# Attention phase: in-place staging of the transposed normalised tiles for batches 1 to 3, and the waits of their fetches and stores

A Trainium2 kernel in raw Bass, reviewed for correctness before it was run.

## The reference

~~~python
import numpy as np
import jax
import jax.numpy as jnp
def _softmax(x, axis=-1):
    return jax.nn.softmax(x, axis=axis)
def _gelu(x):
    return jax.nn.gelu(x, approximate=True)
def _silu(x):
    return jax.nn.silu(x)
def _sigmoid(x):
    return jax.nn.sigmoid(x)
def _layernorm(x, axis=-1, eps=1e-05):
    m = jnp.mean(x, axis=axis, keepdims=True)
    v = jnp.var(x, axis=axis, keepdims=True)
    return (x - m) / jnp.sqrt(v + eps)
def _scatter_add(tgt, idx, src, axis=0):
    return tgt.at[idx].add(src)
def _segment_sum(src, seg, n):
    return jax.ops.segment_sum(src, seg, n)
kernel_name = 'mk_decoder_preln_d1_seqx_r2_4d5424'
def setup_inputs(seed: int=0):
    np.random.seed(seed)
    _w = jnp.asarray
    def _rec_inputs():
        import jax
        import jax.numpy as jnp
        _rk = jax.random.key(seed)
        x = 7.22e-05 + 1 * jax.random.normal(jax.random.fold_in(_rk, 1), (4, 1024, 512), jnp.float32)
        _lenS = 1024 - jax.random.randint(jax.random.fold_in(_rk, 7), (4,), 0, max(1, 1024 // 4) + 1, jnp.int32)
        _lenS2 = 64 - jax.random.randint(jax.random.fold_in(_rk, 8), (4,), 0, max(1, 64 // 4) + 1, jnp.int32)
        _ctx_1024P = jax.random.normal(jax.random.fold_in(_rk, 11), (4, 16, 512), jnp.float32)
        _ctx_1024c = jax.random.dirichlet(jax.random.fold_in(_rk, 511), 0.3 * jnp.ones((16,), jnp.float32), (4, 64))
        _ctx_1024t = jnp.einsum('bsk,bkd->bsd', _ctx_1024c, _ctx_1024P)
        _ctx_1024t = _ctx_1024t * jax.lax.rsqrt(jnp.mean(jnp.square(_ctx_1024t)) + 1e-12) * 0.953939
        ctx_1024 = 2.81802e-05 + 1.00001 * (_ctx_1024t + 0.3 * jax.random.normal(jax.random.fold_in(_rk, 611), (4, 64, 512), jnp.float32))
        return (x, ctx_1024)
    x, ctx_1024 = _rec_inputs()
    def _L0_attn_setup():
        import jax, jax.numpy as jnp
        import numpy as np
        NUM_HEADS = 16
        HEAD_DIM = 64
        NEG_INF = -1000000000.0
        def rotary_embedding(x, seq_len, head_dim):
            positions = jnp.arange(seq_len)
            dim_pairs = jnp.arange(0, head_dim, 2)
            freqs = 1.0 / 10000.0 ** (dim_pairs / head_dim)
            angles = positions[:, None] * freqs[None, :]
            cos = jnp.cos(angles)[:, None, :]
            sin = jnp.sin(angles)[:, None, :]
            x1 = x[..., ::2]
            x2 = x[..., 1::2]
            out1 = x1 * cos - x2 * sin
            out2 = x1 * sin + x2 * cos
            return jnp.stack([out1, out2], axis=-1).reshape(x.shape)
        key = jax.random.key(seed)
        k1, k2, k3 = jax.random.split(key, 3)
        batch, seq_len, embed_dim = (2, 1024, 512)
        x = jax.random.normal(k1, (batch, seq_len, embed_dim), dtype=jnp.float32)
        W_qkv = jax.random.normal(k2, (embed_dim, 3 * NUM_HEADS * HEAD_DIM), dtype=jnp.float32) * 0.02
        W_out = jax.random.normal(k3, (NUM_HEADS * HEAD_DIM, embed_dim), dtype=jnp.float32) * 0.02
        return {'x': x, 'W_qkv': W_qkv, 'W_out': W_out}
    _L0_attn_all = _L0_attn_setup()
    _L0_attn_in = {k: v for k, v in _L0_attn_all.items() if k in ('W_qkv', 'W_out')}
    del _L0_attn_all
    def _L0_xattn_setup():
        import jax, jax.numpy as jnp
        import numpy as np
        B, T_Q, T_KV, D = (4, 1024, 2048, 512)
        H = 16
        HD = D // H
        EPS_LN = 1e-05
        EPS_NORM = 1e-12
        def _layernorm(x, g, b):
            mu = jnp.mean(x, axis=-1, keepdims=True)
            var = jnp.mean(jnp.square(x - mu), axis=-1, keepdims=True)
            return (x - mu) * jax.lax.rsqrt(var + EPS_LN) * g + b
        key = jax.random.key(seed)
        ks = jax.random.split(key, 12)
        inp = {'query': jax.random.normal(ks[0], (B, T_Q, D), jnp.float32), 'key': jax.random.normal(ks[1], (B, T_KV, D), jnp.float32), 'value': jax.random.normal(ks[2], (B, T_KV, D), jnp.float32), 'Wq': jax.random.normal(ks[3], (D, D), jnp.float32) * 0.02, 'Wk': jax.random.normal(ks[4], (D, D), jnp.float32) * 0.02, 'Wv': jax.random.normal(ks[5], (D, D), jnp.float32) * 0.02, 'Wo': jax.random.normal(ks[6], (D, D), jnp.float32) * 0.01, 'bo': jnp.zeros((D,), jnp.float32), 'Wbeta': jax.random.normal(ks[7], (H, D), jnp.float32) * 0.02, 'bbeta': jnp.zeros((H,), jnp.float32), 'Walpha': jax.random.normal(ks[8], (H, D), jnp.float32) * 0.02, 'balpha': jnp.full((H,), -1.0, jnp.float32), 'gq': jnp.ones((HD,), jnp.float32), 'bq': jnp.zeros((HD,), jnp.float32), 'gk': jnp.ones((HD,), jnp.float32), 'bk': jnp.zeros((HD,), jnp.float32)}
        return inp
    _L0_xattn_all = _L0_xattn_setup()
    _L0_xattn_in = {k: v for k, v in _L0_xattn_all.items() if k in ('Wq', 'Wk', 'Wv', 'Wo', 'bo', 'Wbeta', 'bbeta', 'Walpha', 'balpha', 'gq', 'bq', 'gk', 'bk')}
    del _L0_xattn_all
    def _L0_ffn_setup():
        import jax, jax.numpy as jnp
        import numpy as np
        EMBED = 512
        NUM_EXPERTS = 8
        TOP_K = 2
        key = jax.random.key(seed)
        ks = jax.random.split(key, 6)
        scale = EMBED ** (-0.5)
        return {'x': jax.random.normal(ks[0], (4, 2048, EMBED), jnp.float32), 'router_w': jax.random.normal(ks[1], (EMBED, NUM_EXPERTS), jnp.float32) * scale, 'router_b': jnp.zeros((NUM_EXPERTS,), jnp.float32), 'we_gate': jax.random.normal(ks[2], (NUM_EXPERTS, EMBED, EMBED), jnp.float32) * scale, 'we_up': jax.random.normal(ks[3], (NUM_EXPERTS, EMBED, EMBED), jnp.float32) * scale, 'we_down': jax.random.normal(ks[4], (NUM_EXPERTS, EMBED, EMBED), jnp.float32) * scale}
    _L0_ffn_all = _L0_ffn_setup()
    _L0_ffn_in = {k: v for k, v in _L0_ffn_all.items() if k in ('router_w', 'router_b', 'we_gate', 'we_up', 'we_down')}
    del _L0_ffn_all
    return {'x': x, 'ctx_1024': ctx_1024, 'L0_attn_W_qkv': _L0_attn_in['W_qkv'], 'L0_attn_W_out': _L0_attn_in['W_out'], 'L0_xattn_Wq': _L0_xattn_in['Wq'], 'L0_xattn_Wk': _L0_xattn_in['Wk'], 'L0_xattn_Wv': _L0_xattn_in['Wv'], 'L0_xattn_Wo': _L0_xattn_in['Wo'], 'L0_xattn_bo': _L0_xattn_in['bo'], 'L0_xattn_Wbeta': _L0_xattn_in['Wbeta'], 'L0_xattn_bbeta': _L0_xattn_in['bbeta'], 'L0_xattn_Walpha': _L0_xattn_in['Walpha'], 'L0_xattn_balpha': _L0_xattn_in['balpha'], 'L0_xattn_gq': _L0_xattn_in['gq'], 'L0_xattn_bq': _L0_xattn_in['bq'], 'L0_xattn_gk': _L0_xattn_in['gk'], 'L0_xattn_bk': _L0_xattn_in['bk'], 'L0_ffn_router_w': _L0_ffn_in['router_w'], 'L0_ffn_router_b': _L0_ffn_in['router_b'], 'L0_ffn_we_gate': _L0_ffn_in['we_gate'], 'L0_ffn_we_up': _L0_ffn_in['we_up'], 'L0_ffn_we_down': _L0_ffn_in['we_down']}
def reference(x, ctx_1024, L0_attn_W_qkv, L0_attn_W_out, L0_xattn_Wq, L0_xattn_Wk, L0_xattn_Wv, L0_xattn_Wo, L0_xattn_bo, L0_xattn_Wbeta, L0_xattn_bbeta, L0_xattn_Walpha, L0_xattn_balpha, L0_xattn_gq, L0_xattn_bq, L0_xattn_gk, L0_xattn_bk, L0_ffn_router_w, L0_ffn_router_b, L0_ffn_we_gate, L0_ffn_we_up, L0_ffn_we_down):
    import jax
    import jax.numpy as jnp
    def _L0_attn_ref(x, W_qkv, W_out):
        import jax, jax.numpy as jnp
        import numpy as np
        NUM_HEADS = 16
        HEAD_DIM = 64
        NEG_INF = -1000000000.0
        def rotary_embedding(x, seq_len, head_dim):
            positions = jnp.arange(seq_len)
            dim_pairs = jnp.arange(0, head_dim, 2)
            freqs = 1.0 / 10000.0 ** (dim_pairs / head_dim)
            angles = positions[:, None] * freqs[None, :]
            cos = jnp.cos(angles)[:, None, :]
            sin = jnp.sin(angles)[:, None, :]
            x1 = x[..., ::2]
            x2 = x[..., 1::2]
            out1 = x1 * cos - x2 * sin
            out2 = x1 * sin + x2 * cos
            return jnp.stack([out1, out2], axis=-1).reshape(x.shape)
        batch, seq_len, embed_dim = x.shape
        qkv = jnp.einsum('bse,ef->bsf', x, W_qkv)
        qkv = qkv.reshape(batch, seq_len, 3, NUM_HEADS, HEAD_DIM)
        q, k, v = (qkv[:, :, 0], qkv[:, :, 1], qkv[:, :, 2])
        q = rotary_embedding(q, seq_len, HEAD_DIM)
        k = rotary_embedding(k, seq_len, HEAD_DIM)
        scale = 1.0 / jnp.sqrt(jnp.asarray(HEAD_DIM, dtype=x.dtype))
        scores = jnp.einsum('bqhd,bkhd->bhqk', q, k) * scale
        mask = jnp.tril(jnp.ones((seq_len, seq_len), dtype=bool))[None, None, :, :]
        scores = jnp.where(mask, scores, NEG_INF)
        weights = jax.nn.softmax(scores, axis=-1)
        out = jnp.einsum('bhqk,bkhd->bqhd', weights, v)
        out = out.reshape(batch, seq_len, NUM_HEADS * HEAD_DIM)
        return jnp.einsum('bsf,fe->bse', out, W_out)
    def _L0_xattn_ref(query, key, value, Wq, Wk, Wv, Wo, bo, Wbeta, bbeta, Walpha, balpha, gq, bq, gk, bk):
        import jax, jax.numpy as jnp
        import numpy as np
        B, T_Q, T_KV, D = (4, 1024, 2048, 512)
        H = 16
        HD = D // H
        EPS_LN = 1e-05
        EPS_NORM = 1e-12
        def _layernorm(x, g, b):
            mu = jnp.mean(x, axis=-1, keepdims=True)
            var = jnp.mean(jnp.square(x - mu), axis=-1, keepdims=True)
            return (x - mu) * jax.lax.rsqrt(var + EPS_LN) * g + b
        Bq, Tq, Dm = query.shape
        Tkv = key.shape[1]
        q = (query @ Wq.T).reshape(Bq, Tq, H, HD)
        k = (key @ Wk.T).reshape(Bq, Tkv, H, HD)
        v = (value @ Wv.T).reshape(Bq, Tkv, H, HD)
        q = _layernorm(q, gq, bq)
        k = _layernorm(k, gk, bk)
        k = k / jnp.maximum(jnp.linalg.norm(k, axis=-1, keepdims=True), EPS_NORM)
        beta = jax.nn.sigmoid(key @ Wbeta.T + bbeta)
        alpha = jax.nn.sigmoid(key @ Walpha.T + balpha)
        k_t = jnp.moveaxis(k, 1, 0)
        v_t = jnp.moveaxis(v, 1, 0)
        b_t = jnp.moveaxis(beta, 1, 0)
        a_t = jnp.moveaxis(alpha, 1, 0)
        M0 = jnp.zeros((Bq, H, HD, HD), query.dtype)
        def step(M, inputs):
            kt, vt, bt, at = inputs
            Mk = jnp.einsum('bhij,bhj->bhi', M, kt)
            erase = at[..., None, None] * jnp.einsum('bhi,bhj->bhij', Mk, kt)
            write = bt[..., None, None] * jnp.einsum('bhi,bhj->bhij', vt, kt)
            return (M - erase + write, None)
        M, _ = jax.lax.scan(step, M0, (k_t, v_t, b_t, a_t))
        out = jnp.einsum('bhij,bthj->bthi', M, q).reshape(Bq, Tq, Dm)
        out = out @ Wo.T + bo
        return out
    def _L0_ffn_ref(x, router_w, router_b, we_gate, we_up, we_down):
        import jax, jax.numpy as jnp
        import numpy as np
        EMBED = 512
        NUM_EXPERTS = 8
        TOP_K = 2
        x_shape = x.shape
        x_flat = x.reshape(-1, x_shape[-1])
        num_tokens = x_flat.shape[0]
        router_logits = x_flat @ router_w + router_b
        topk_weights, topk_indices = jax.lax.top_k(router_logits, k=TOP_K)
        topk_weights = jax.nn.softmax(topk_weights, axis=-1)
        token_idx_mesh = jnp.repeat(jnp.arange(num_tokens), TOP_K)
        expert_idx_mesh = topk_indices.reshape(-1)
        sort_permutation = jnp.argsort(expert_idx_mesh)
        sorted_expert_idx = expert_idx_mesh[sort_permutation]
        sorted_token_idx = token_idx_mesh[sort_permutation]
        group_sizes = jnp.bincount(sorted_expert_idx, length=NUM_EXPERTS)
        sorted_tokens = x_flat[sorted_token_idx]
        ff_gate = jax.lax.ragged_dot(sorted_tokens, we_gate, group_sizes)
        ff_up = jax.lax.ragged_dot(sorted_tokens, we_up, group_sizes)
        activated = jax.nn.silu(ff_gate) * ff_up
        ff_out = jax.lax.ragged_dot(activated, we_down, group_sizes)
        sorted_weights = topk_weights.reshape(-1)[sort_permutation]
        ff_out = ff_out * sorted_weights[:, None]
        output_flat = jnp.zeros_like(x_flat).at[sorted_token_idx].add(ff_out)
        return output_flat.reshape(x_shape)
    x = x + _L0_attn_ref(_layernorm(x, axis=-1), L0_attn_W_qkv, L0_attn_W_out)
    x = x + _L0_xattn_ref(_layernorm(x, axis=-1), ctx_1024, ctx_1024, L0_xattn_Wq, L0_xattn_Wk, L0_xattn_Wv, L0_xattn_Wo, L0_xattn_bo, L0_xattn_Wbeta, L0_xattn_bbeta, L0_xattn_Walpha, L0_xattn_balpha, L0_xattn_gq, L0_xattn_bq, L0_xattn_gk, L0_xattn_bk)
    x = x + _L0_ffn_ref(_layernorm(x, axis=-1), L0_ffn_router_w, L0_ffn_router_b, L0_ffn_we_gate, L0_ffn_we_up, L0_ffn_we_down)
    return x
_drawn_inputs = setup_inputs
def setup_inputs(seed=0):
    import zlib
    import numpy as np
    out = dict(_drawn_inputs(seed))
    spreads = {'L0_xattn_bo': (0.0, 0.1),
     'L0_xattn_bbeta': (0.0, 0.1),
     'L0_xattn_balpha': (-1.0, 0.2),
     'L0_xattn_gq': (1.0, 0.2),
     'L0_xattn_bq': (0.0, 0.1),
     'L0_xattn_gk': (1.0, 0.2),
     'L0_xattn_bk': (0.0, 0.1),
     'L0_ffn_router_b': (0.0, 0.1)}
    factors = {}
    for name, (base, spread) in spreads.items():
        noise = np.random.default_rng([zlib.crc32(name.encode()), seed]).standard_normal(out[name].shape)
        drawn = base * np.exp(spread * noise) if base else spread * noise
        out[name] = jnp.asarray(drawn.astype(out[name].dtype))
    for name, factor in factors.items():
        out[name] = (out[name] * factor).astype(out[name].dtype)
    return out
~~~

## The kernel before

This version passed the check below.

Parts that the change does not touch are left out, as marked.

~~~python
from contextlib import ExitStack
import concourse.bass as bass
from concourse import mybir
import numpy as np
F32 = mybir.dt.float32
F32R = mybir.dt.float32r
BF16 = mybir.dt.bfloat16
I32 = mybir.dt.int32
U32 = mybir.dt.uint32
ALU = mybir.AluOpType
ACT = mybir.ActivationFunctionType
AXX = mybir.AxisListType.X
P = 128
B, T, D = 4, 1024, 512
TOK = B * T
NT = TOK // P
ET = D // P
H, HD = 16, 64
SCALE = HD ** -0.5
assert SCALE == 0.125
GH = 4
G = H // GH
QT = T // P
GW = 3 * GH * HD
WCOLS = ET * GW
XH, XD = 16, 32
TC = 64
CT = B * TC // P
NE = 8
BLK = 256
REG = TOK + BLK
NBLK = (2 * TOK) // BLK + NE - 1
NTAB = NBLK + 3
EPS = 1e-5
EPS_NORM = 1e-12
HW = D + 4
C_TOK, C_TOP, C_GAP = D, D + 1, D + 2
CREDIT = 2
MASKED = -1e30
def program(nc, io):
    dram = {}
    def scratch(name, shape, dt):
        dram[name] = nc.dram_tensor("scr_" + name, shape, dt).ap()
# ... lines 44 to 52 left out
    with ExitStack() as keep:
        scan = {
            "k2": keep.enter_context(nc.sbuf_tensor("scan_k", [P, TC, XD], F32)),
            "v2": keep.enter_context(nc.sbuf_tensor("scan_v", [P, TC, XD // 2], F32)),
            "ab": keep.enter_context(nc.sbuf_tensor("scan_ab", [P, 2, TC], F32)),
        }
        early = {
            "xT": keep.enter_context(nc.sbuf_tensor("early_xT", [P, 2, ET, T], F32R)),
            "wq": keep.enter_context(nc.sbuf_tensor("early_wq", [P, 2, ET, 2 * P], F32R)),
            "wv": keep.enter_context(nc.sbuf_tensor("early_wv", [P, 2, ET, GH * HD], F32R)),
# ... lines 63 to 65 left out
    with ExitStack() as keep:
        route = {
            "expert": keep.enter_context(nc.sbuf_tensor("expert", [P, NTAB], F32)),
            "tab": keep.enter_context(nc.sbuf_tensor("tab", [P, 4, NTAB], I32)),
# ... lines 70 to 72 left out
class Room:
# ... lines 74 to 82 left out
    def sb(self, name, shape, dt=F32):
        return self.ctx.enter_context(self.nc.sbuf_tensor(self.name + name, shape, dt))
    def ps(self, name, shape, dt=F32):
        return self.ctx.enter_context(self.nc.psum_tensor(self.name + name, shape, dt))
    def sem(self, name):
        self.sems.append(self.nc.alloc_semaphore(self.name + name))
# ... lines 89 to 107 left out
def context_phase(nc, io, dram, scan, early):
    with Room(nc, "c_") as rm:
        xT, wq, wv = early["xT"], early["wq"], early["wv"]
        xt = rm.sb("xt", [P, QT, D])
        xn = rm.sb("xn", [P, 2, D])
        raw = rm.sb("raw", [P, 2, T])
        bst = rm.sb("bst", [P, 6])
        mv = rm.sb("mv", [P, 2, 2])
        sd = rm.sb("sd", [P, 2])
        rstd = rm.sb("rstd", [P, 2])
# ... lines 118 to 125 left out
        bk = rm.sb("bk", [P, XD])
        ident = rm.sb("ident", [P, P])
        kx = rm.sb("kx", [P, D])
        sq = rm.sb("sq", [P, D])
# ... lines 130 to 141 left out
        s_eps = rm.sem("eps")
        s_x = [rm.sem(f"x{i}") for i in range(2)]
        s_raw = [rm.sem(f"raw{i}") for i in range(2)]
        s_whi = rm.sem("whi")
        s_wlo = rm.sem("wlo")
        s_bn = rm.sem("bn")
        s_mv = rm.sem("mv")
        s_sd = rm.sem("sd")
        s_rstd = rm.sem("rstd")
        s_xn = rm.sem("xn")
        s_xt = rm.sem("xt")
        s_xhi = rm.sem("xhi")
        s_xlo = rm.sem("xlo")
# ... lines 155 to 175 left out
        def _(sp):
            sp.dma_start(ident[:, :], io["ident"]).then_inc(s_id, 16)
            for half in range(2):
                rows = io["x"][half * T // 2:(half + 1) * T // 2, :]
                sp.dma_start(xt[:, half * 4:half * 4 + 4, :], rows.rearrange("(j p) d -> p j d", p=P)
                             ).then_inc(s_x[half], 16)
            sp.dma_start(ctx[:, :, :], io["ctx"].rearrange("(t p) d -> p t d", p=P)).then_inc(s_in, 16)
            for dst, src in ((wk, "wkT"), (wvc, "wvT"), (wg, "wgT")):
# ... lines 184 to 197 left out
        def _(gp):
# ... lines 199 to 201 left out
            for i, w in enumerate((wq, wv)):
                gp.wait_ge(s_whi, i + 1)
                gp.tensor_tensor(w[:, 1, :, :].rearrange("p e n -> p (e n)"), raw[:, i, :],
                                 w[:, 0, :, :].rearrange("p e n -> p (e n)").bitcast(F32),
                                 ALU.subtract).then_inc(s_wlo, 1)
        @block.scalar
        def _(act):
            def ln_scale(t):
                act.wait_ge(s_mv, t + 1)
                act.activation(sd[:, t % 2:t % 2 + 1], mv[:, t % 2, 1:2], ACT.Sqrt, bias=eps[:, 0:1],
                               scale=1.0).then_inc(s_sd, 1)
            act.wait_ge(s_eps, 1)
            ln_scale(0)
            for t in range(QT):
                if t + 1 < QT:
                    ln_scale(t + 1)
                act.wait_ge(s_xt, t + 1)
                act.activation(xT[:, 0, :, t * P:(t + 1) * P],
                               pX[t % 2][:, :].rearrange("p (e t) -> p e t", e=ET), ACT.Copy).then_inc(s_xhi, 1)
# ... lines 221 to 242 left out
        def _(pe):
            pe.wait_ge(s_id, 16)
            for t in range(QT):
# ... lines 246 to 248 left out
                for e in range(ET):
                    mm = pe.transpose(pX[t % 2][:, e * P:(e + 1) * P], xn[:, t % 2, e * P:(e + 1) * P],
                                      ident[:, :])
                mm.then_inc(s_xt, 1)
            pe.wait_ge(s_in, n_in)
            for c in range(CT):
                for e in range(ET):
                    mm = pe.transpose(pT[c][:, e * P:(e + 1) * P], ctx[:, c, e * P:(e + 1) * P], ident[:, :])
                mm.then_inc(s_tr, 1)
            for c in range(CT):
# ... lines 259 to 268 left out
            for c in range(CT):
                pe.wait_ge(s_g3, c + 1)
                pe.wait_ge(s_trc, c + 1)
                pe.transpose(pT[c][0:2 * XH, 0:P], gt[:, c, :], ident[:, :]).then_inc(s_gT, 1)
        @block.vector
        def _(dve):
            ch = Chain(dve, s_dve)
            def stats(t):
                dve.wait_ge(s_x[t // 4], 16)
                dve.bn_stats(bst[:, :], xt[:, t, :]).then_inc(s_bn, 1)
                dve.wait_ge(s_bn, t + 1)
                dve.bn_aggr(mv[:, t % 2, :], bst[:, :]).then_inc(s_mv, 1)
                dve.wait_ge(s_mv, t + 1)
            def normalise(t):
# ... lines 283 to 285 left out
                if t >= 2:
                    dve.wait_ge(s_xt, t - 1)
                dve.tensor_scalar(xn[:, t % 2, :], xt[:, t, :], mv[:, t % 2, 0:1],
                                  rstd[:, t % 2:t % 2 + 1], ALU.subtract, ALU.mult).then_inc(s_xn, 1)
            def low(t):
                dve.wait_ge(s_xhi, t + 1)
                cols = slice(t * P, (t + 1) * P)
                dve.tensor_tensor(xT[:, 1, :, cols], pX[t % 2][:, :].rearrange("p (e t) -> p e t", e=ET),
                                  xT[:, 0, :, cols].bitcast(F32), ALU.subtract).then_inc(s_xlo, 1)
            stats(0)
            for t in range(QT):
# ... lines 297 to 310 left out
            for c in range(CT):
# ... lines 312 to 314 left out
                dve.tensor_tensor(heads(kx[:, :]), heads(pK[:, :]), per_head(st[:, 0, :]),
                                  ALU.subtract).then_inc(s_pk, 1)
                dve.wait_ge(s_mm, 3 * c + 3)
                dve.tensor_tensor(gt[:, c, :], pG[:, 0:2 * XH], gb[:, :], ALU.add).then_inc(s_g1, 1)
# ... lines 319 to 327 left out
                ch.step(dve.tensor_tensor(sq[:, :], kx[:, :], kx[:, :], ALU.mult))
                dve.tensor_reduce(st[:, 3, :], heads(sq[:, :]), AXX, ALU.add).then_inc(s_rt, 1)
                dve.wait_ge(s_rs, 2 * c + 2)
                ch.step(dve.tensor_scalar(st[:, 5, :], st[:, 4, :], EPS_NORM, None, ALU.max))
                ch.step(dve.reciprocal(st[:, 5, :], st[:, 5, :]))
                dve.tensor_tensor(heads(kn[:, c, :]), heads(kx[:, :]), per_head(st[:, 5, :]),
                                  ALU.mult).then_inc(s_kn, 1)
                dve.wait_ge(s_kn, c + 1)
            for c in range(CT):
                dve.wait_ge(s_g2, c + 1)
                ch.step(dve.tensor_scalar(gt2[:, c, :], gt2[:, c, :], 1.0, None, ALU.add))
                dve.reciprocal(gt[:, c, :], gt2[:, c, :]).then_inc(s_g3, 1)
def attention_phase(nc, io, dram, scan, early):
    with Room(nc, "a_") as rm:
        wq, wv, xT = early["wq"], early["wv"], early["xT"]
        raw = rm.sb("raw", [P, 2, T])
        cos = rm.sb("cos", [P, T])
        sin = rm.sb("sin", [P, T])
        scl = rm.sb("scl", [P, 1])
        tmp = rm.sb("tmp", [P, 2, 2, 512])
        part = rm.sb("part", [P, 2, 512])
        xt = rm.sb("xt", [P, 2, D])
        xs = rm.sb("xs", [P, 2, P])
        bst = rm.sb("bst", [P, 6])
        mv = rm.sb("mv", [P, 2])
        nw = rm.sb("nw", [P, 5])
        rot = rm.sb("rot", [P, 4, T], F32R)
        qs = rm.sb("qs", [P, 2, T], F32R)
        kh = rm.sb("kh", [P, 2, T], F32R)
        kl = rm.sb("kl", [P, 2, T], F32R)
        v2 = rm.sb("v2", [P, 2, QT, GH, 2, HD], F32R)
        pb = [rm.sb(f"pb{i}", [P, T // (1 + i)]) for i in range(2)]
        pt = [rm.sb(f"pt{i}", [P, 2, QT // (1 + i), 2 * P], F32R) for i in range(2)]
        otmp = rm.sb("otmp", [HD, 2 * P])
        ot = rm.sb("ot", [HD, 4, 2 * P])
        rsum = rm.sb("rsum", [P, 2, P])
        rT = rm.sb("rT", [P, P])
        nmax = rm.sb("nmax", [P, GH * QT])
        ident = rm.sb("ident", [P, P])
        identb = rm.sb("identb", [P, P], BF16)
        maskb = rm.sb("maskb", [P, P], BF16)
        M = rm.sb("M", [P, XD // 2, XD])
        sp1 = rm.sb("sp1", [P, XD // 2, XD])
        coef = rm.sb("coef", [P, XD // 2])
        S = [rm.ps(f"S{i}", [P, T // (1 + i)]) for i in range(2)]
        PT = [rm.ps(f"PT{i}", [P, 512]) for i in range(2)]
        O = rm.ps("O", [P, 512])
        Z = [rm.ps(f"Z{i}", [P, 512]) for i in range(2)]
# ... lines 376 to 403 left out
        s_scan = rm.sem("scan")
        s_x = [rm.sem(f"x{i}") for i in range(2)]
        s_bn = rm.sem("bn")
        s_mv = rm.sem("mv")
        s_rstd = rm.sem("rstd")
        s_xn = rm.sem("xn")
        s_xt = rm.sem("xt")
        s_xs = rm.sem("xs")
        s_xst = rm.sem("xst")
        NG = B * G
        U = NG * GH * QT
        GU = GH * QT
        NPAIR = U // 2
        ORDER = (7, 0, 6, 1, 5, 2, 4, 3)
        PAIRS = (3, 0, 2, 1)
        TURN = (5, 6, 9, 10)
        uses = [qt // 4 + 1 for qt in ORDER]
        PER = sum(uses)
# ... lines 422 to 432 left out
        QSTEPS = (2, 0, 1, 3, 2, 1, 0, 3, 2, 1, 1)
        VSTEPS = {7: 5, 8: 3, 9: 2, 11: 6, 23: 5, 24: 3, 25: 2, 27: 6}
        VLAST = {13: 8, 23: 8, 24: 5, 25: 3, 26: 2, 27: 6}
# ... lines 436 to 460 left out
        TILES = (3, 15, 27, 35, 47, 59, 67, 79)
# ... lines 462 to 510 left out
        def _(sp):
            sp.dma_start(cos[:, :], io["cos"]).then_inc(s_const, 16)
            sp.dma_start(sin[:, :], io["sin"]).then_inc(s_const, 16)
            sp.dma_start(ident[:, :], io["ident"]).then_inc(s_const, 16)
            def stack(hg):
                i, sl = hg // 2, hg % 2
# ... lines 517 to 521 left out
                                 rot[sl * 32:sl * 32 + 32, r, :].bitcast(F32)).then_inc(s_stack[sl], 16)
                    for dup in range(2):
                        p0 = dup * 64 + (r % 2) * 32
                        sp.dma_start((kh, kl)[r // 2][p0:p0 + 32, sl, :].bitcast(F32),
                                     rot[64 + sl * 32:64 + sl * 32 + 32, r, :].bitcast(F32)
                                     ).then_inc(s_stack[sl], 16)
            def store(k):
                hg, pr = k // (QT // 2), k % (QT // 2)
                b, h = hg // H, hg % H
                t, f, o = b * QT + 2 * PAIRS[pr], h // 2, h % 2
                sp.wait_ge(s_ofree, k + 1)
                sp.dma_start(dram["attT"][t:t + 2, o * HD:(o + 1) * HD, f * P:(f + 1) * P]
                             .rearrange("a d t -> d a t"),
                             ot[:, k % 4, :].rearrange("d (a t) -> d a t", a=2)).then_inc(s_ost[k % 4], 16)
            def store_sums(b):
                sp.wait_ge(s_zfree, zi[("s", b, 0)] + 1)
                for g in range(G):
                    sp.dma_start(dram["rinv"][g * GH:(g + 1) * GH, b:b + 1, :, :].rearrange("h o q p -> h (o q) p"),
                                 rT[g * GH * QT:(g + 1) * GH * QT, :]).then_inc(s_rst, 16)
            def fetch_tile(m):
                if m >= 2:
                    sp.wait_ge(s_xt, 2 * m - 2)
                sp.dma_start(xt[:, m % 2, :], io["x"][T + m * P:T + (m + 1) * P, :]).then_inc(s_x[m % 2], 16)
            def store_tile(m, a):
                b, t = m // QT + 1, m % QT
                sp.wait_ge(s_xs, 2 * m + a + 1)
                sp.dma_start(dram["xnT"][b:b + 1, a * 2 * P:(a + 1) * 2 * P, t * P:(t + 1) * P]
                             .rearrange("o (e p) t -> p (o e) t", p=P), xs[:, :, :]).then_inc(s_xst, 16)
            stack(0)
            stack(1)
            for half in range(2):
                for b in range(B):
                    p0 = half * B * XH + b * XH
                    dst = slice(p0, p0 + XH)
                    rows = slice(b * TC, (b + 1) * TC)
                    sp.dma_start(scan["k2"][dst, :, :],
                                 dram["kc"][rows, :].rearrange("t (h j) -> h t j", h=XH)).then_inc(s_scan, 16)
                    v = dram["vc"][rows, :].rearrange("t (h a i) -> h a t i", h=XH, a=2)
                    sp.dma_start(scan["v2"][dst, :, :], v[:, half]).then_inc(s_scan, 16)
                    for a in range(2):
                        sp.dma_start(scan["ab"][dst, a, :], dram["ba"][a * XH:(a + 1) * XH, rows]
                                     ).then_inc(s_scan, 16)
            for u in range(U + 6):
                if values_turn(u - 1) is not None:
                    store(values_turn(u - 1))
                if u % (2 * QT) in (0, QT + 2) and 0 < u < U - QT:
                    stack(u // QT + 1)
                if sums_turn(u - 1) is not None:
                    store_sums(sums_turn(u - 1))
# ... lines 571 to 576 left out
            for i in range(4):
                sp.wait_ge(s_ost[i], 16 * NPAIR // 4)
            sp.wait_ge(s_xst, 32 * QT * (B - 1))
        @block.gpsimd
        def _(gp):
# ... lines 582 to 587 left out
            def load(k):
# ... lines 589 to 595 left out
                if p[0] == "x":
                    gp.wait_ge(s_xst, 32 * QT * p[1])
                    src = dram["xnT"][p[1], p[2] * P:(p[2] + 1) * P, :]
                elif p[0] == "wq":
# ... lines 600 to 603 left out
            def low(p):
                k = pidx[p]
                if p[0] != "x":
                    hi, lo = target(p)
                    gp.wait_ge(s_high, k + 1)
                    gp.tensor_tensor(lo, raw[:, k % 2, :], hi.bitcast(F32), ALU.subtract).then_inc(s_wlow, 1)
                if k + 2 < len(pieces):
                    load(k + 2)
# ... lines 612 to 617 left out
                             base=0, pattern=[[-1, P]], channel_multiplier=1).then_inc(s_pool, 1)
            def rope_add(i, c):
                gp.wait_ge(s_zfree, zi[("q", i, 2 * c + 1)] + 1)
                gp.tensor_tensor(tmp[:, c, 0, :], tmp[:, c, 0, :], part[:, 0, :], ALU.subtract).then_inc(s_radd, 1)
                gp.tensor_tensor(tmp[:, c, 1, :], tmp[:, c, 1, :], part[:, 1, :], ALU.add).then_inc(s_radd, 1)
            def rope_low(i, c):
                cols = slice(c * 512, (c + 1) * 512)
                for r in range(2):
                    gp.wait_ge(s_rhi, 4 * i + 2 * c + r + 1)
                    gp.tensor_tensor(rot[:, 2 + r, cols], tmp[:, c, r, :], rot[:, r, cols].bitcast(F32),
                                     ALU.subtract).then_inc(s_rot, 1)
            rs = Chain(gp, s_rstd)
            rs.step(gp.memset(nw[:, 4:5], -0.5))
            def norm_tile(m):
                gp.wait_ge(s_mv, m + 1)
                rs.step(gp.tensor_scalar(nw[:, 0:1], mv[:, 1:2], EPS, None, ALU.add))
                rs.step(gp.tensor_tensor(nw[:, 1:2], nw[:, 0:1], nw[:, 4:5], ALU.pow))
                rs.step(gp.tensor_tensor(nw[:, 2:3], nw[:, 1:2], nw[:, 1:2], ALU.mult))
                rs.step(gp.tensor_tensor(nw[:, 2:3], nw[:, 2:3], nw[:, 0:1], ALU.mult))
                rs.step(gp.tensor_scalar(nw[:, 2:3], nw[:, 2:3], -0.5, 1.5, ALU.mult, ALU.add))
                rs.step(gp.tensor_tensor(nw[:, 3:4], nw[:, 1:2], nw[:, 2:3], ALU.mult))
                gp.tensor_scalar(xt[:, m % 2, :], xt[:, m % 2, :], mv[:, 0:1], nw[:, 3:4], ALU.subtract,
                                 ALU.mult).then_inc(s_xn, 1)
            for c in range(2):
                rope_add(0, c)
                rope_low(0, c)
            low(pieces[0])
            ch = Chain(gp, s_sc)
            half = XD // 2
            bv = scan["v2"]
            def context_start():
                gp.wait_ge(s_scan, 16 * 32)
                ch.do(gp.memset(M[:, :, :], 0.0))
                ch.step(gp.tensor_tensor(bv[:, :, :], bv[:, :, :],
                                         scan["ab"][:, 0, :].unsqueeze(2).broadcast_to([P, TC, half]), ALU.mult))
            def context_row(t):
                kt = scan["k2"][:, t:t + 1, :].broadcast_to([P, half, XD])
                ch.step(gp.tensor_tensor(sp1[:, :, :], M[:, :, :], kt, ALU.mult))
                w = XD // 2
                while w:
                    ch.step(gp.tensor_tensor(sp1[:, :, 0:w], sp1[:, :, 0:w], sp1[:, :, w:2 * w], ALU.add))
                    w //= 2
                ch.step(gp.tensor_tensor(coef[:, :].unsqueeze(2), sp1[:, :, 0:1],
                                         scan["ab"][:, 1, t:t + 1].unsqueeze(1).broadcast_to([P, half, 1]),
                                         ALU.mult))
                ch.step(gp.tensor_tensor(coef[:, :].unsqueeze(1), bv[:, t:t + 1, :],
                                         coef[:, :].unsqueeze(1), ALU.subtract))
                ch.step(gp.tensor_tensor(sp1[:, :, :], kt, coef[:, :].unsqueeze(2).broadcast_to([P, half, XD]),
                                         ALU.mult))
# ... lines 667 to 686 left out
        def _(pe):
# ... lines 688 to 737 left out
            def turn(u):
# ... lines 739 to 741 left out
                for s in range(uses[u % QT]):
                    if k + s >= 2:
                        pe.wait_ge(s_ptlo, k + s - 1)
                    for kt in range(4 * s, min(qt + 1, 4 * s + 4)):
                        mm = pe.transpose(PT[(k + s) % 2][:, (kt % 4) * P:(kt % 4 + 1) * P],
                                          pb[u % 2][:, kt * P:(kt + 1) * P], ident[:, :])
                    mm.then_inc(s_ptfull, 1)
            def values(k):
# ... lines 750 to 752 left out
                if k:
                    pe.wait_ge(s_ofree, k)
                if k % (GU // 2) == 0:
                    pe.wait_ge(s_zfree, zi[("v", n, 3)] + 1)
                nk = 2 * PAIRS[j] + 2
                for part, ready in ((0, s_pthi), (1, s_ptlo)):
                    pe.wait_ge(ready, done)
                    for kt in range(nk):
                        c0 = P if kt == nk - 1 else 0
                        mm = pe.matmul(O[:, c0:2 * P], v2[:, n % 2, kt, h, :, :].rearrange("p a d -> p (a d)"),
                                       pt[j % 2][:, part, kt, c0:2 * P],
                                       start=kt == 0 and part == 0, stop=kt == nk - 1 and part == 1)
                mm.then_inc(s_pv, 1)
            def turn_tile(u, m, a):
                if m + a:
                    pe.wait_ge(s_xs, 2 * m + a)
                pe.wait_ge(s_xn, m + 1)
                if values_done(u):
                    pe.wait_ge(s_ofree, values_done(u))
                for k in range(2):
                    mm = pe.transpose(O[:, (2 + k) * P:(3 + k) * P],
                                      xt[:, m % 2, (2 * a + k) * P:(2 * a + k + 1) * P], ident[:, :])
                mm.then_inc(s_xt, 1)
            def fill(u, late):
                if u >= U:
                    return
                q, v = q_steps(u), v_steps(u)
                if q:
                    half = (q[1] + q[2] + 1) // 2
                    for k in range(half, q[2]) if late else range(q[1], half):
                        project(q[0], k)
                if v:
                    half = (v[1] + v[2] + 1) // 2
                    for k in range(half, v[2]) if late else range(v[1], half):
                        project_v(v[0], k)
            for k in range(16):
                project(0, k)
            for k in range(32):
                project_v(0, k)
            for u in range(-4, 0):
                fill(u, 0)
                fill(u, 1)
            for u in range(U + 6):
# ... lines 796 to 798 left out
                if b is not None:
                    z_ready(("s", b, 0))
                    pe.wait_ge(s_exp, GU * G * (b + 1))
                    pe.transpose(zbank(("s", b, 0))[:, 0:P], rsum[:, b % 2, :], ident[:, :]).then_inc(s_zfull, 1)
                fill(u, 0)
                if 2 <= u < U + 2:
# ... lines 805 to 809 left out
                if values_turn(u) is not None:
                    for a in range(2):
                        for lag in range(1, 4):
                            if tile_in(u, 9 + 4 * a + lag) is not None:
                                pe.wait_ge(s_xs, 2 * tile_in(u, 9 + 4 * a + lag) + a + 1)
                    values(values_turn(u))
        @block.scalar
# ... lines 817 to 888 left out
        def _(dve):
            dve.wait_ge(s_tab, 2)
            def x_low(p):
                k = pidx[p]
                hi, lo = target(p)
                dve.wait_ge(s_high, k + 1)
                dve.tensor_tensor(lo, raw[:, k % 2, :], hi.bitcast(F32), ALU.subtract).then_inc(s_xlow, 1)
            def rope_mult(i, j):
                c, a = j // 2, j % 2
                z = ("q", i, j)
                first, second = (cos, sin) if a == 0 else (sin, cos)
                cols = slice(c * 512, (c + 1) * 512)
                dve.wait_ge(s_zfull, zi[z] + 1)
                if i:
                    dve.wait_ge(s_rot, 4 * i - 2 + 2 * c)
                if a and i + c:
                    dve.wait_ge(s_radd, 4 * i + 2 * c)
                out = (tmp[:, c, 0, :], tmp[:, c, 1, :]) if a == 0 else (part[:, 0, :], part[:, 1, :])
                dve.tensor_tensor(out[0], zbank(z)[:, :], first[:, cols], ALU.mult).then_inc(s_rm, 1)
                dve.tensor_tensor(out[1], zbank(z)[:, :], second[:, cols], ALU.mult).then_inc(s_zfree, 1)
            def tile_stats(m):
                dve.wait_ge(s_x[m % 2], 16 * (m // 2 + 1))
                dve.bn_stats(bst[:, :], xt[:, m % 2, :]).then_inc(s_bn, 1)
                dve.wait_ge(s_bn, m + 1)
                if m:
                    dve.wait_ge(s_xn, m)
                dve.bn_aggr(mv[:, :], bst[:, :]).then_inc(s_mv, 1)
            def tile_out(m, a):
                dve.wait_ge(s_xt, 2 * m + a + 1)
                if m + a:
                    dve.wait_ge(s_xst, 16 * (2 * m + a))
                dve.tensor_copy(xs[:, :, :].rearrange("p e t -> p (e t)"), O[:, 2 * P:4 * P]).then_inc(s_xs, 1)
            def v_low(n, j):
                dve.wait_ge(s_vhi, 4 * n + j + 1)
                dve.tensor_tensor(v2[:, n % 2, 2 * j:2 * j + 2, :, 1, :],
                                  zbank(("v", n, j))[:, :].rearrange("p (t h d) -> p t h d", t=2, h=GH),
                                  v2[:, n % 2, 2 * j:2 * j + 2, :, 0, :].bitcast(F32),
                                  ALU.subtract).then_inc(s_zfree, 1)
            def rowmax(u):
                cols = (tile_of(u) + 1) * P
                dve.wait_ge(s_sfull, u + 1)
                dve.tensor_reduce(nmax[:, u % GU:u % GU + 1], S[u % 2][:, 0:cols], AXX, ALU.max,
                                  negate=True).then_inc(s_nb, 1)
            def part_low(u):
                qt, k = tile_of(u), pt_index(u)
                q = slice((qt % 2) * P, (qt % 2 + 1) * P)
                for s in range(uses[u % QT]):
                    m = min(4, qt + 1 - 4 * s)
                    dve.wait_ge(s_pthi, k + s + 1)
                    dve.tensor_tensor(pt[u % 2][:, 1, 4 * s:4 * s + m, q],
                                      PT[(k + s) % 2][:, 0:m * P].rearrange("p (k q) -> p k q", k=m),
                                      pt[u % 2][:, 0, 4 * s:4 * s + m, q].bitcast(F32),
                                      ALU.subtract).then_inc(s_ptlo, 1)
            def sums(b):
                dve.wait_ge(s_zfull, zi[("s", b, 0)] + 1)
# ... lines 944 to 977 left out
def memory_phase(nc, io, dram, route):
    with Room(nc, "m_") as rm:
# ... lines 980 to 1004 left out
        bq = rm.sb("bq", [P, 1])
        ident = rm.sb("ident", [P, P])
        zero = rm.sb("zero", [P, BLK // P, HW])
        eps = rm.sb("eps", [P, 1])
# ... lines 1009 to 1017 left out
        st = rm.sb("st", [P, 2, 6])
        mv = rm.sb("mv", [P, 2, 2])
        sd = rm.sb("sd", [P, 2])
        rs = rm.sb("rs", [P, 2])
# ... lines 1022 to 1042 left out
        names = (
# ... lines 1044 to 1046 left out
            "an ahi alo A x2 x2b "
            "bn mv sd rs n2 hn "
            "T nhi nlo Q "
            "hmean qc sq hvar hsd hrs qn "
# ... lines 1051 to 1057 left out
        WPIECE = 2 * WCOLS // 3
        hnf = hn[:, :, :].rearrange("p t d -> p (t d)")
        wraw = [hnf[:, 0:WPIECE], hnf[:, WPIECE:2 * WPIECE], x2b[:, :, :].rearrange("p t d -> p (t d)")]
        CR = 2
        LAG = 4
# ... lines 1063 to 1102 left out
        def _(sp):
# ... lines 1104 to 1109 left out
            for dst, src in ((wo[:, :, :], io["woT"].rearrange("(e p) n -> p e n", p=P)),
                             (rw[:, :, :], io["rw"].rearrange("(e p) n -> p e n", p=P)),
                             (rbias[:, :], io["rb"].partition_broadcast(P)),
                             (bo[:, :], io["bo"].partition_broadcast(P)),
                             (gq[:, :], io["gq"]), (bq[:, :], io["bq"]), (ident[:, :], io["ident"])):
                sp.dma_start(dst, src).then_inc(s["c"], 16)
            sp.wait_ge(s["pool"], 8)
# ... lines 1117 to 1218 left out
        def _(pe):
# ... lines 1220 to 1228 left out
            def step(r, i):
                t = r * QT + i
                def turn(kind, lag, src, ready):
                    pe.wait_ge(s[ready], t - lag + 1)
                    wait_turn(pe, r, kind, i - lag)
                    for e in range(ET):
                        mm = pe.transpose(pT[slot(kind, r, i - lag)][:, e * P:(e + 1) * P],
                                          src[:, e * P:(e + 1) * P], ident[:, :])
                    mm.then_inc(s["T"], 1)
                def att_out(f0, f1):
# ... lines 1239 to 1298 left out
        def _(act):
# ... lines 1300 to 1312 left out
            def step(r, i):
# ... lines 1314 to 1332 left out
                if here(r, i):
                    act.wait_ge(s["mv"], lnorm(r, i, 0))
                    act.activation(sd[:, 0:1], mv[:, 0, 1:2], ACT.Sqrt, bias=eps[:, 0:1]).then_inc(s["sd"], 1)
                b = memory_of(r, i)
                if b is not None:
# ... lines 1338 to 1352 left out
                if here(r, i - 2):
                    act.wait_ge(s["mv"], lnorm(r, i, 1))
                    act.activation(sd[:, 1:2], mv[:, 1, 1:2], ACT.Sqrt, bias=eps[:, 0:1]).then_inc(s["sd"], 1)
            att_high(0, 0)
            sweep(act, step)
        @block.vector
        def _(dve):
# ... lines 1360 to 1363 left out
            for i in range(3):
                o = slice(i * WPIECE, (i + 1) * WPIECE)
                dve.wait_ge(s["wh"], i + 1)
                dve.tensor_tensor(ww[:, 1, o], wraw[i], ww[:, 0, o].bitcast(F32),
                                  ALU.subtract).then_inc(s["wl"], 1)
            dve.wait_ge(s["pool"], 15)
            dve.wait_ge(s["wl"], 3)
            dve.tensor_copy(hn[:, :, D:HW], tok[:, :].unsqueeze(2).broadcast_to([P, QT, HW - D])).then_inc(s["aux"], 1)
            dve.wait_ge(s["c"], 16 * 7)
            def att_low(r, j):
                dve.wait_ge(s["ahi"], r * QT + j + 1 + CR)
                dve.tensor_tensor(ap[:, j % 2, 1, :, :], att[:, j % 2, :, :],
                                  ap[:, j % 2, 0, :, :].bitcast(F32), ALU.subtract).then_inc(s["alo"], 1)
            def norm(r, i, k, src, dst, sem):
                c = lnorm(r, i, k)
                dve.bn_stats(st[:, k, :], src).then_inc(s["bn"], 1)
                wait_alone(dve, s["bn"], c, s["any"])
                dve.bn_aggr(mv[:, k, :], st[:, k, :]).then_inc(s["mv"], 1)
                dve.wait_ge(s["sd"], c)
                dve.reciprocal(rs[:, k:k + 1], sd[:, k:k + 1]).then_inc(s["rs"], 1)
                dve.wait_ge(s["rs"], c)
                dve.tensor_scalar(dst, src, mv[:, k, 0:1], rs[:, k:k + 1], ALU.subtract,
                                  ALU.mult).then_inc(s[sem], 1)
            def step(r, i):
                if here(r, i - 1):
                    j = i - 1
                    dve.wait_ge(s["nhi"], r * QT + j + 1)
                    dve.tensor_tensor(nT[:, j % 2, 1, :, :],
                                      pT[slot("n", r, j)][:, :].rearrange("p (e t) -> p e t", e=ET),
                                      nT[:, j % 2, 0, :, :].bitcast(F32), ALU.subtract).then_inc(s["nlo"], 1)
                if here(r, i - 2):
                    j = i - 2
                    dve.wait_ge(s["qhi"], r * QT + j + 1)
                    dve.tensor_tensor(qT[:, j % 2, 1, :, :], qf[:, :].rearrange("p (e t) -> p e t", e=ET),
                                      qT[:, j % 2, 0, :, :].bitcast(F32), ALU.subtract).then_inc(s["qlo"], 1)
                if here(r, i + 1):
                    att_low(r, i + 1)
# ... lines 1401 to 1410 left out
                if b is not None:
                    for q in range(4):
                        dve.wait_ge(s["mwh"], 4 * b + q + 1)
                        dve.tensor_tensor(mw[:, 1, q, :], product_bank(i, q)[:, :], mw[:, 0, q, :].bitcast(F32),
                                          ALU.subtract).then_inc(s["mwl"], 1)
                if here(r, i - 1):
                    j = i - 1
# ... lines 1418 to 1427 left out
                    dve.tensor_tensor(qc[:, j % 2, :].rearrange("p (h j) -> p h j", h=XH), q3,
                                      hs3[:, j % 2, :].unsqueeze(2).broadcast_to([P, XH, XD]),
                                      ALU.subtract).then_inc(s["qc"], 1)
                    dve.wait_ge(s["sq"], c)
                    dve.tensor_reduce(hs1[:, j % 2, :], sq[:, :].rearrange("p (h j) -> p h j", h=XH), AXX,
# ... lines 1433 to 1451 left out
                if here(r, i - 3):
# ... lines 1453 to 1461 left out
                    dve.tensor_tensor(hn[:, j % QT, C_GAP:C_GAP + 1], top8[:, j % QT, 0:1],
                                      top8[:, j % QT, 1:2], ALU.subtract).then_inc(s["aux"], 1)
                    dve.wait_ge(s["dc"], u + 2)
                    dve.tensor_copy(idx[:, j % 2, :], ix8[:, :]).then_inc(s["dc"], 1)
# ... lines 1466 to 1505 left out
            for e in range(NE):
                ch.step(dve.tensor_scalar(t0, itf[:, :], end[:, e:e + 1], None, ALU.is_ge))
                ch.step(dve.tensor_tensor(E, E, t0, ALU.add))
                ch.step(dve.scalar_tensor_tensor(out=before, in0=t0, scalar=nb[:, e:e + 1], in1=before,
                                                 op0=ALU.mult, op1=ALU.add))
            ch.step(dve.tensor_tensor(before, itf[:, :], before, ALU.subtract))
            ch.step(dve.tensor_scalar(before, before, float(BLK), None, ALU.mult))
            ch.step(dve.tensor_scalar(t1, E, NE - 0.5, None, ALU.is_lt))
# ... lines 1514 to 1521 left out
def expert_phase(nc, io, dram, route):
    with Room(nc, "e_") as rm:
        WM = ET * D
        RT = BLK // P
# ... lines 1526 to 1550 left out
        CR = 2
        HALF = WM // 2
        SKIP = 1 << 16
        block = rm.ctx.enter_context(nc.Block())
        @block.sync
        def _(sp):
            def load_rows(j):
                r = sp.value_load(route["tab"][0:1, 1, bass.ds(j, 1)], min_val=0, max_val=NE * REG)
                sp.dma_start(rows[:, :, :], dram["hs"][bass.ds(r, BLK), :].rearrange("(t p) d -> p t d", p=P)
                             ).then_inc(s["rows"], 16)
            sp.dma_start(ident[:, :], io["ident"]).then_inc(s["id"], 16)
            load_rows(0)
            with sp.Fori(0, NBLK) as j:
# ... lines 1564 to 1710 left out
        def _(dve):
# ... lines 1712 to 1714 left out
            def turn_low(j, t):
                dve.wait_ge(s["thi"], 2 * j + t + 1)
                dve.tensor_tensor(hT[:, t, 1, :], pT[1][:, :], hT[:, t, 0, :].bitcast(F32),
                                  ALU.subtract).then_inc(s["tlo"], 1)
            def act_low(j, t):
                dve.wait_ge(s["ahi"], 2 * j + t + 1)
                dve.tensor_tensor(aT[:, t, 1, :], pT[0][:, :], aT[:, t, 0, :].bitcast(F32),
                                  ALU.subtract).then_inc(s["alo"], 1)
            def weight_low(j, k, h):
                dve.wait_ge(s[f"whi{k}"], j + 1)
                c = slice(h * HALF, (h + 1) * HALF)
                dve.tensor_tensor(w[:, k, 1, c], raw[:, k, c], w[:, k, 0, c].bitcast(F32),
                                  ALU.subtract).then_inc(s[f"wlo{k}"], 1)
            def mult(j, t):
                dve.wait_ge(s["U"], 2 * j + t + 1 + CR)
# ... lines 1730 to 1777 left out
def kernel(**inputs):
# ... lines 1779 to 1791 left out
    rot = np.tile(angles.T, (GH, 1))
    arrays = {
# ... lines 1794 to 1800 left out
        "gq": np.tile(a["L0_xattn_gq"], P // XD)[:, None], "bq": np.tile(a["L0_xattn_bq"], P // XD)[:, None],
# ... lines 1802 to 1808 left out
    io = {n[3:]: nc.dram_tensor(n, x.shape, mybir.dt.from_np(x.dtype), kind="ExternalInput").ap()
          for n, x in arrays.items()}
    io["out"] = nc.dram_tensor("out", (TOK + BLK, D), F32, kind="ExternalOutput").ap()
# ... lines 1812 to 1815 left out
~~~

## The change

While each batch but the last runs, the attention phase normalises and transposes the x tiles of the next batch and stores them to `xnT`. The change drops the staging buffer `xs`: each transposed half is copied from PSUM back over the half of `xt` it came from and stored from there. DVE then need not wait for the previous store before copying the next half. The fetch of tile m into a reused slot now waits for the stores of tile m-2 to finish, not only for its transposes.

~~~diff
--- before.py
+++ after.py
@@ -345,10 +345,9 @@
         sin = rm.sb("sin", [P, T])
         scl = rm.sb("scl", [P, 1])
         tmp = rm.sb("tmp", [P, 2, 2, 512])
         part = rm.sb("part", [P, 2, 512])
-        xt = rm.sb("xt", [P, 2, D])
-        xs = rm.sb("xs", [P, 2, P])
+        xt = rm.sb("xt", [P, 2, ET, P])
         bst = rm.sb("bst", [P, 6])
         mv = rm.sb("mv", [P, 2])
         nw = rm.sb("nw", [P, 5])
         rot = rm.sb("rot", [P, 4, T], F32R)
@@ -539,15 +538,15 @@
                     sp.dma_start(dram["rinv"][g * GH:(g + 1) * GH, b:b + 1, :, :].rearrange("h o q p -> h (o q) p"),
                                  rT[g * GH * QT:(g + 1) * GH * QT, :]).then_inc(s_rst, 16)
             def fetch_tile(m):
                 if m >= 2:
-                    sp.wait_ge(s_xt, 2 * m - 2)
-                sp.dma_start(xt[:, m % 2, :], io["x"][T + m * P:T + (m + 1) * P, :]).then_inc(s_x[m % 2], 16)
+                    sp.wait_ge(s_xst, 32 * m - 32)
+                sp.dma_start(xt[:, m % 2, :, :].rearrange("p e t -> p (e t)"), io["x"][T + m * P:T + (m + 1) * P, :]).then_inc(s_x[m % 2], 16)
             def store_tile(m, a):
                 b, t = m // QT + 1, m % QT
                 sp.wait_ge(s_xs, 2 * m + a + 1)
                 sp.dma_start(dram["xnT"][b:b + 1, a * 2 * P:(a + 1) * 2 * P, t * P:(t + 1) * P]
-                             .rearrange("o (e p) t -> p (o e) t", p=P), xs[:, :, :]).then_inc(s_xst, 16)
+                             .rearrange("o (e p) t -> p (o e) t", p=P), xt[:, m % 2, 2 * a:2 * a + 2, :]).then_inc(s_xst, 16)
             stack(0)
             stack(1)
             for half in range(2):
                 for b in range(B):
@@ -635,9 +634,9 @@
                 rs.step(gp.tensor_tensor(nw[:, 2:3], nw[:, 1:2], nw[:, 1:2], ALU.mult))
                 rs.step(gp.tensor_tensor(nw[:, 2:3], nw[:, 2:3], nw[:, 0:1], ALU.mult))
                 rs.step(gp.tensor_scalar(nw[:, 2:3], nw[:, 2:3], -0.5, 1.5, ALU.mult, ALU.add))
                 rs.step(gp.tensor_tensor(nw[:, 3:4], nw[:, 1:2], nw[:, 2:3], ALU.mult))
-                gp.tensor_scalar(xt[:, m % 2, :], xt[:, m % 2, :], mv[:, 0:1], nw[:, 3:4], ALU.subtract,
+                gp.tensor_scalar(xt[:, m % 2, :, :], xt[:, m % 2, :, :], mv[:, 0:1], nw[:, 3:4], ALU.subtract,
                                  ALU.mult).then_inc(s_xn, 1)
             for c in range(2):
                 rope_add(0, c)
                 rope_low(0, c)
@@ -770,9 +769,9 @@
                 if values_done(u):
                     pe.wait_ge(s_ofree, values_done(u))
                 for k in range(2):
                     mm = pe.transpose(O[:, (2 + k) * P:(3 + k) * P],
-                                      xt[:, m % 2, (2 * a + k) * P:(2 * a + k + 1) * P], ident[:, :])
+                                      xt[:, m % 2, 2 * a + k, :], ident[:, :])
                 mm.then_inc(s_xt, 1)
             def fill(u, late):
                 if u >= U:
                     return
@@ -907,18 +906,17 @@
                 dve.tensor_tensor(out[0], zbank(z)[:, :], first[:, cols], ALU.mult).then_inc(s_rm, 1)
                 dve.tensor_tensor(out[1], zbank(z)[:, :], second[:, cols], ALU.mult).then_inc(s_zfree, 1)
             def tile_stats(m):
                 dve.wait_ge(s_x[m % 2], 16 * (m // 2 + 1))
-                dve.bn_stats(bst[:, :], xt[:, m % 2, :]).then_inc(s_bn, 1)
+                dve.bn_stats(bst[:, :], xt[:, m % 2, :, :].rearrange("p e t -> p (e t)")).then_inc(s_bn, 1)
                 dve.wait_ge(s_bn, m + 1)
                 if m:
                     dve.wait_ge(s_xn, m)
                 dve.bn_aggr(mv[:, :], bst[:, :]).then_inc(s_mv, 1)
             def tile_out(m, a):
                 dve.wait_ge(s_xt, 2 * m + a + 1)
-                if m + a:
-                    dve.wait_ge(s_xst, 16 * (2 * m + a))
-                dve.tensor_copy(xs[:, :, :].rearrange("p e t -> p (e t)"), O[:, 2 * P:4 * P]).then_inc(s_xs, 1)
+                dve.tensor_copy(xt[:, m % 2, 2 * a:2 * a + 2, :].rearrange("p e t -> p (e t)"),
+                                O[:, 2 * P:4 * P]).then_inc(s_xs, 1)
             def v_low(n, j):
                 dve.wait_ge(s_vhi, 4 * n + j + 1)
                 dve.tensor_tensor(v2[:, n % 2, 2 * j:2 * j + 2, :, 1, :],
                                   zbank(("v", n, j))[:, :].rearrange("p (t h d) -> p t h d", t=2, h=GH),
~~~

## The check

The check is the build for the chip, then a run in the instruction-level simulator with its race detector on. The run must end, and the outputs must be finite and agree with the reference within bounds. The ways it can end:

A. it passes
B. a data race: two accesses to the same memory (SBUF, PSUM or DRAM) that nothing orders, a PSUM bank conflict among them
C. a semaphore race: a wait that different increments can meet, or an increment or clear that is not ordered with a wait and can change what the wait sees
D. deadlock or hang: instructions wait on each other for ever, whether the build finds the cycle, the simulator stops, or the run times out
E. NaN or inf turns up in an output or on the way
F. wrong values: finite, but they differ from the reference by more than the check allows
G. a read of memory that was never written or still holds another tile's data, or an access out of bounds
H. the build refuses the kernel: no space, an operand or instruction that the hardware rules do not allow, or a check of the builder such as low-precision accumulation
I. the chip stops the program with an error

## The review, before the run

**Layout and legality.** `xt` becomes `[P, 2, ET, P]`, the same bytes as `[P, 2, D]`. The `"p e t -> p (e t)"` views are contiguous. `bn_stats` still sees 512 elements, each transpose 128 columns, and the store a `[P, 2, P]` source. 1 KiB per partition is freed. Nothing here troubles the build.

**In-place overwrite.** `tile_out(m, a)` waits for `s_xt >= 2m+a+1`, so PE has finished reading chunks 2a and 2a+1. The second half still reads chunks 2 and 3, which the first copy does not touch. The stats and normalise reads come before `s_xn`, which PE waits for. Safe.

**PSUM bank O.** `turn_tile` still waits on `s_xs` and `s_ofree`, and `values` still follows the visible `s_xs` waits. Unchanged.

**Slot reuse.** Tile m reuses tile m-2's slot. Stores through tile m-2 number 2(m-1), which is 32m-32 increments, so the threshold is right as a total. PE's reads are covered through `s_xt`, `s_xs` and the store.

**Deadlock.** Tile starts two apart in `TILES` differ by at least 20 turns. The last transpose of a tile is at lag 13 (`9 + 4 * a`). The stores a fetch needs should therefore come earlier in SP's program. No cycle found.

**What `s_xst` means now: least trusted.** Before, `tile_out` held `dve.wait_ge(s_xst, 16 * (2 * m + a))`. Store k+1 needed copy k+1, and that copy needed store k complete. At most one store was in flight, so any value of the single semaphore named an exact set of finished stores. That wait protected `xs`, but it also serialised the increments. It is gone, and `store_tile` itself waits only for `s_xs`.

Number the stores from 0. The starts are 3, 15, 27, 35, 47 and so on, with transposes at lags 9 and 13. The SP loop's tile lines are not shown. The likely order is fetch at lag 0 and store about one turn after its transpose:
- store(0,0) and store(0,1), numbers 0 and 1, around turns 13 and 17
- store(1,0), number 2, around turn 25
- fetch(2) at turn 27, waiting for `s_xst >= 32`

At that wait three stores have been issued, worth 48 increments. The wait means numbers 0 and 1; by the count alone, numbers 0 and 2 would also reach 32. No earlier wait on `s_xst` orders number 2 after the completion of number 1.

The same happens at fetch(4), turn 47. It needs 96, but store(3,0), number 6, was issued around turn 45, so 112 are possible. At gaps of 12 turns the issued total exceeds the threshold; at the gaps of 8 (fetch(3) at 35) it equals the threshold.

The Trainium skill's page "DMA: Bandwidth & Descriptors" says completion is not FIFO per issuing engine, and that two DMAs in flight on one semaphore let a later one's increments fill the count. The same SP queue does not repair this. If the count is met early, the fetch is issued before store(m-2,1) has completed. Neighbouring code splits its semaphores per slot (`s_x[m % 2]`, `s_ost[k % 4]`, `s_stack[sl]`); `s_xst` stayed single.

**Other `s_xst` waits.** SP's final wait for `32 * QT * (B - 1)` is the full total. The gpsimd wait for `32 * QT * p[1]` looks safe. The next batch's first store comes about 50 turns later, behind work that needs the x pieces loaded after that wait.

**Numerics and uninitialised reads.** Values are unchanged, and every byte stored was written first. In actual timing the stores are several turns apart, so wrong values are unlikely; the unordered count is what a detector would object to.

**What could save it.** Hidden lines that issue store(m-1,0) after fetch(m), or a detector that treats one queue's DMAs as ordered.

Chances: A 23%, B 9%, C 61%, D 3%, E 0.5%, F 1%, G 1%, H 1%, I 0.5%.

Forecast: C.

## The result

The version failed with a semaphore race.

~~~text
SemaphoreRace: SP (I-639) waits for semaphore $142 a_xst >= 96, which can be met by SP (I-629) (incremented it to 96) and also by SP (I-635) (incremented it to 112): on hardware the wait may pass after either.
~~~

## The repair

A later version passed the same check. Against the failing version:

~~~diff
--- before.py
+++ after.py
@@ -402,19 +402,19 @@
         s_rst = rm.sem("rst")
         s_scan = rm.sem("scan")
         s_x = [rm.sem(f"x{i}") for i in range(2)]
         s_bn = rm.sem("bn")
         s_mv = rm.sem("mv")
         s_rstd = rm.sem("rstd")
         s_xn = rm.sem("xn")
         s_xt = rm.sem("xt")
         s_xs = rm.sem("xs")
-        s_xst = rm.sem("xst")
+        s_xst = [rm.sem(f"xst{i}") for i in range(2)]
         NG = B * G
         U = NG * GH * QT
         GU = GH * QT
         NPAIR = U // 2
         ORDER = (7, 0, 6, 1, 5, 2, 4, 3)
         PAIRS = (3, 0, 2, 1)
         TURN = (5, 6, 9, 10)
         uses = [qt // 4 + 1 for qt in ORDER]
         PER = sum(uses)
@@ -533,25 +533,25 @@
                              .rearrange("a d t -> d a t"),
                              ot[:, k % 4, :].rearrange("d (a t) -> d a t", a=2)).then_inc(s_ost[k % 4], 16)
             def store_sums(b):
                 sp.wait_ge(s_zfree, zi[("s", b, 0)] + 1)
                 for g in range(G):
                     sp.dma_start(dram["rinv"][g * GH:(g + 1) * GH, b:b + 1, :, :].rearrange("h o q p -> h (o q) p"),
                                  rT[g * GH * QT:(g + 1) * GH * QT, :]).then_inc(s_rst, 16)
             def fetch_tile(m):
                 if m >= 2:
-                    sp.wait_ge(s_xst, 32 * m - 32)
+                    sp.wait_ge(s_xst[m % 2], 32 * (m // 2))
                 sp.dma_start(xt[:, m % 2, :, :].rearrange("p e t -> p (e t)"), io["x"][T + m * P:T + (m + 1) * P, :]).then_inc(s_x[m % 2], 16)
             def store_tile(m, a):
                 b, t = m // QT + 1, m % QT
                 sp.wait_ge(s_xs, 2 * m + a + 1)
                 sp.dma_start(dram["xnT"][b:b + 1, a * 2 * P:(a + 1) * 2 * P, t * P:(t + 1) * P]
-                             .rearrange("o (e p) t -> p (o e) t", p=P), xt[:, m % 2, 2 * a:2 * a + 2, :]).then_inc(s_xst, 16)
+                             .rearrange("o (e p) t -> p (o e) t", p=P), xt[:, m % 2, 2 * a:2 * a + 2, :]).then_inc(s_xst[m % 2], 16)
             stack(0)
             stack(1)
             for half in range(2):
                 for b in range(B):
                     p0 = half * B * XH + b * XH
                     dst = slice(p0, p0 + XH)
                     rows = slice(b * TC, (b + 1) * TC)
                     sp.dma_start(scan["k2"][dst, :, :],
                                  dram["kc"][rows, :].rearrange("t (h j) -> h t j", h=XH)).then_inc(s_scan, 16)
@@ -569,37 +569,39 @@
                     store_sums(sums_turn(u - 1))
                 if tile_in(u, 0) is not None:
                     fetch_tile(tile_in(u, 0))
                 for a in range(2):
                     if tile_in(u, 11 + 4 * a) is not None:
                         store_tile(tile_in(u, 11 + 4 * a), a)
             sp.wait_ge(s_rst, 16 * G * B)
             for i in range(4):
                 sp.wait_ge(s_ost[i], 16 * NPAIR // 4)
-            sp.wait_ge(s_xst, 32 * QT * (B - 1))
+            for i in range(2):
+                sp.wait_ge(s_xst[i], 16 * QT * (B - 1))
         @block.gpsimd
         def _(gp):
             gp.memset(scl[0:64, :], SCALE).then_inc(s_pool, 1)
             gp.wait_ge(s_pool, 1)
             gp.memset(scl[64:P, :], 1.0).then_inc(s_pool, 1)
             gp.wait_ge(s_pool, 2)
             gp.memset(identb[:, :], 0.0).then_inc(s_pool, 1)
             gp.memset(maskb[:, :], 0.0).then_inc(s_pool, 1)
             def load(k):
                 p = pieces[k]
                 if k >= 2:
                     q = pieces[k - 2]
                     if q[0] == "x":
                         gp.wait_ge(s_xlow, xcount[q])
                     else:
                         gp.wait_ge(s_wlow, wcount[q])
                 if p[0] == "x":
-                    gp.wait_ge(s_xst, 32 * QT * p[1])
+                    for i in range(2):
+                        gp.wait_ge(s_xst[i], 16 * QT * p[1])
                     src = dram["xnT"][p[1], p[2] * P:(p[2] + 1) * P, :]
                 elif p[0] == "wq":
                     src = io["wqk"][pair_of(p[1])]
                 else:
                     src = io["wv"][p[1] % G]
                 gp.dma_start(raw[:, k % 2, :], src).then_inc(s_load[k % 2], 16)
             def low(p):
                 k = pidx[p]
                 if p[0] != "x":
~~~

## Why

**The cause.** One semaphore counts the landed stores of both `xt` slots, and the change removed what made that count exact.

Before the change, `tile_out` held `dve.wait_ge(s_xst, 16 * (2 * m + a))`. A store needs its copy, because `store_tile` waits for `s_xs >= 2 * m + a + 1`, and that copy needed every earlier store to have landed. At most one store was in flight, so each value of `s_xst` named a fixed set of finished stores. The wait existed for the reuse of `xs`. With `xs` gone it was removed, and nothing else held each store until the one before had landed.

The same change made `fetch_tile` depend on that count: `sp.wait_ge(s_xst, 32 * m - 32)`. It had waited for `s_xt`, which PE increments.

**The message, counted.** The GpSimd wait asks for multiples of 256 and the last SP wait for 768, so an SP wait for 96 can only be `32 * m - 32` with m = 4. Each store adds 16. Counted in issue order, the sixth store, (2,1), makes 96 and the seventh, (3,0), makes 112.

The repair's diff prints the SP loop: fetch at `tile_in(u, 0)`, stores at `tile_in(u, 11 + 4 * a)`. Taking `TILES = (3, 15, 27, 35, 47, ...)` as the start turns:
- store(2,1) is issued at turn 27 + 15 = 42;
- store(3,0) at turn 35 + 11 = 46;
- fetch(4) at turn 47.

So seven stores, worth 112, are issued before a wait that means the first six. SP has not waited for store(2,1) before it issues store(3,0). Increments of store(3,0) can therefore make up the 96 while part of store(2,1) is missing. Fetch(4) then refills slot 0, from which store(2,1) reads.

**The repair.** Two lines remove the fault. The stores now use `.then_inc(s_xst[m % 2], 16)`, and the fetch waits with `sp.wait_ge(s_xst[m % 2], 32 * (m // 2))`.

Before fetch(m), only tiles m-2, m-4 and so on have stored from that slot. They are m // 2 tiles of 32 increments each. Tile m's own stores cannot come earlier, since they depend on its fetch through `s_x`, `s_mv`, `s_xn`, `s_xt` and `s_xs`. The threshold is thus every increment issued so far on that semaphore. For m = 4 it is 64, from tiles 0 and 2, and store(3,0) counts on the other semaphore.

This is a cure and does not merely silence the check: the fetch now waits for the very stores that read its slot. The list of two semaphores, the GpSimd loop (`16 * QT * p[1]` on each) and the final SP loop (`16 * QT * (B - 1)` = 384 = 12 tiles × 32) only carry the split through the remaining waits. They keep the totals right and are not the fix.

Putting the old DVE wait back into `tile_out` would also make the count exact, at the cost of serialising the stores (not run).

**Not settled.** By the same turns, store(1,0) at 26 comes before fetch(2) at 27, so its wait for 32 looks equally ambiguous. The message names only the wait for 96, and why the earlier one was not reported is not shown. The body of `tile_in` is not printed, so the turn numbers rest on reading `TILES` as start turns.

## On a chip

It may do harm: if fetch(4) passes early and writes while store(2,1) is still reading, it overwrites bytes of `xt`, and wrong columns go into `xnT`. This rests on the code and on the Trainium skill's page "DMA: Bandwidth & Descriptors", which says that completion is not in issue order and reports stale data on trn2 from two DMAs in flight on one semaphore. The same page says that within one queue of one SDMA engine an earlier descriptor has finished reading by the time a later one completes; where store and fetch put a partition on the same engine this may protect these bytes, but nothing orders different engines. No chip run of this kernel is shown, and the stores are issued several turns apart, so it may strike rarely or never.

## The review in hindsight

The forecast was right. The deciding step was to ask what the deleted DVE wait did besides guarding `xs`: "That wait protected `xs`, but it also serialised the increments." From there the review counted issued stores against each threshold, and its fetch(4) line, "It needs 96, but store(3,0), number 6, was issued around turn 45, so 112 are possible", gives both numbers of the tool's message.

Two details differ. The store lags are 11 and 15, so the turns are one later than guessed (14, 18, 26, 46); that changes nothing, since store(m-1,0) still comes one turn before the fetch at gaps of 12. The review also put fetch(2) first as the exposed wait, while the tool named the wait for 96; the evidence does not explain that difference.

One saving case it held open, "Hidden lines that issue store(m-1,0) after fetch(m)", is closed by the loop printed in the repair for these gaps.

## What to carry to other kernels

When a buffer is removed, ask what else its waits ordered: a wait that guards reuse may also be all that keeps DMAs on one semaphore from being in flight together. For every wait on a DMA semaphore, count all the increments that can have been issued by then; if the total exceeds the threshold and nothing holds the later transfers until the earlier ones have landed, the wait may not name a particular transfer, as the wait for 96 did not here. Give each slot its own semaphore, check that each threshold then equals everything that can have been issued on it by that wait, and carry the split into every other wait on the old count.
